# A change to a kernel

A Trainium2 kernel in raw Bass. Each change is traced through the code before it is run; then its result is given, and at the end why.

## The inputs

The reference program's inputs, by name, type and shape:

~~~text
x: float32 [16, 256, 256]
cond_1024: float32 [16, 256]
fside_BxS_0: float32 [16, 256]
mask_BxS_bk0: bool [16, 256]
L0_cond_ada_w: float32 [256, 1536]
L0_cond_ada_b: float32 [1536]
L0_cond_ssm_w1: float32 [256, 256]
L0_cond_ssm_b1: float32 [256]
L0_cond_ssm_w2: float32 [256, 256]
L0_cond_ssm_b2: float32 [256]
L0_cond_ff_w1: float32 [256, 512]
L0_cond_ff_b1: float32 [512]
L0_cond_ff_w2: float32 [512, 256]
L0_cond_ff_b2: float32 [256]
L1_cond_W_mod: float32 [256, 1536]
L1_cond_b_mod: float32 [1536]
L1_cond_W_qkv: float32 [256, 3072]
L1_cond_W_out: float32 [1024, 256]
L1_cond_b_out: float32 [256]
L1_cond_W1: float32 [256, 1024]
L1_cond_b1: float32 [1024]
L1_cond_W2: float32 [1024, 256]
L1_cond_b2: float32 [256]
L2_cond_ada_w: float32 [256, 768]
L2_cond_ada_b: float32 [768]
L2_cond_ssm_w1: float32 [256, 256]
L2_cond_ssm_b1: float32 [256]
L2_cond_ssm_w2: float32 [256, 256]
L2_cond_ssm_b2: float32 [256]
L2_cond_bwd_w1: float32 [256, 256]
L2_cond_bwd_b1: float32 [256]
L2_cond_bwd_w2: float32 [256, 256]
L2_cond_bwd_b2: float32 [256]
L2_cond_ffada_w: float32 [256, 768]
L2_cond_ffada_b: float32 [768]
L2_cond_ff_w1: float32 [256, 512]
L2_cond_ff_b1: float32 [512]
L2_cond_ff_w2: float32 [512, 256]
L2_cond_ff_b2: float32 [256]
L3_cond_Wq: float32 [256, 256]
L3_cond_bq: float32 [256]
L3_cond_Wk: float32 [256, 256]
L3_cond_bk: float32 [256]
L3_cond_Wv: float32 [256, 256]
L3_cond_bv: float32 [256]
L3_cond_W1: float32 [256, 1024]
L3_cond_b1: float32 [1024]
L3_cond_W2: float32 [1024, 256]
L3_cond_b2: float32 [256]
L3_cond_Wc: float32 [512, 1536]
L3_cond_bc: float32 [1536]
L3_cond_ln1_g: float32 [256]
L3_cond_ln1_b: float32 [256]
L3_cond_ln2_g: float32 [256]
L3_cond_ln2_b: float32 [256]
~~~

## The kernel

This version passes the check below. Parts that the changes do not touch are left out, as marked.

~~~python
from contextlib import ExitStack
import concourse.bass as bass
from concourse import mybir
ALU = mybir.AluOpType
ACT = mybir.ActivationFunctionType
F32 = mybir.dt.float32
F32R = mybir.dt.float32r
I32 = mybir.dt.int32
U8 = mybir.dt.uint8
AX_X = mybir.AxisListType.X
P = 128
BATCH, SEQ, D = 16, 256, 256
TPB = SEQ // P
DC = D // P
ROWW = TPB * D
HEADS, DH = 16, 64
INNER = HEADS * DH
PAIRS = HEADS // 2
GB = 2
GROUPS = BATCH // GB
GW = GB * SEQ
NPH = 8
# ... lines 23 to 26 left out
def bass_cond_blocks(nc, t, out):
# ... lines 28 to 42 left out
    SLICES = [1] + [GROUPS if p - 1 in HID else BATCH for p in range(1, NPH)]
# ... lines 44 to 55 left out
    VEC_SRC, BIAS_AT, LN_AT = [], {}, {}
    def vec_rows(src):
        at = sum(v.shape[0] // P for v in VEC_SRC)
# ... lines 59 to 72 left out
    ctx = ExitStack()
    with ctx:
        def sb(name, shape, dt=F32, scope=ctx):
            return scope.enter_context(nc.sbuf_tensor(name, shape, dt))
        def sem(name):
            return ctx.enter_context(nc.semaphore(name))
        x = sb("x", [P, BATCH * ROWW])
        stage = sb("stage", [P, 1024])
        mod = sb("mod", [P, NPH, 2, DC, BATCH])
        vecs = sb("vecs", [P, NVEC])
        ident = sb("ident", [P, P])
# ... lines 84 to 104 left out
        xb = sb("xb", [P, GB, ROWW], scope=ffn)
        upd = sb("upd", [P, GB, ROWW], scope=ffn)
        act2 = sb("act2", [P, GB, ROWW], scope=ffn)
        gates = sb("gates", [P, 2 * GB, 2 * D], scope=ffn)
# ... lines 109 to 128 stand in the diff
            sb(f"{name}_front", [P, front], scope=scope)
            made = [sb(n, shape, scope=scope) for n, shape in others]
            scope.close()
            return sb(name, [P, words], F32R), made
# ... lines 133 to 141 left out
                                            ("b2row", [BATCH, 2 * D])])
        WA, WB = [wahi, walo], [wbhi, wblo]
        bwdrow = sb("bwdrow", [BATCH, D])
        condT = sb("condT", [P, 2, BATCH, DC])
# ... lines 146 to 152 stand in the diff
            W = WA if p % 2 == 0 else WB
            n1 = DC * W1_COLS[p]
            v1 = [w[:, 0:n1].rearrange("p (k m) -> p k m", k=DC) for w in W]
            if not W2_CHUNKS[p]:
# ... lines 157 to 159 left out
        pro_loads = sem("pro_loads"); x_loaded = sem("x_loaded"); mask_rows = sem("mask_rows"); cond_tp = sem("cond_tp"); cond_cols = sem("cond_cols")
        consts = sem("consts"); ident_zero = sem("ident_zero"); silu_ready = sem("silu_ready"); x_rest = sem("x_rest"); x_mid = sem("x_mid"); cond_loaded = sem("cond_loaded")
        c_loaded = sem("c_loaded"); c_mm = sem("c_mm"); c_done = sem("c_done"); c_stored = sem("c_stored")
        c_step = sem("c_step"); ada_loaded = [sem(f"ada_loaded{m}") for m in range(len(ADA))]
        w_loaded = sem("w_loaded"); w_hi = sem("w_hi"); w_lo = sem("w_lo")
# ... lines 165 to 171 stand in the diff
        x_new = sem("x_new"); x_tmp = sem("x_tmp"); x_stored = sem("x_stored")
        zeros = sem("zeros"); q_scaled = sem("q_scaled")
        proj_mm = sem("proj_mm"); proj_hi = sem("proj_hi"); proj_lo = sem("proj_lo")
        v_hi = sem("v_hi"); v_lo = sem("v_lo"); s_mm = sem("s_mm"); max_ready = sem("max_ready")
        nmax_ready = sem("nmax_ready"); exp_ready = sem("exp_ready"); rinv_ready = sem("rinv_ready")
        prob_ready = sem("prob_ready"); prob_ready1 = sem("prob_ready1"); pt_mm = sem("pt_mm"); pt_hi = sem("pt_hi")
        pt_lo = sem("pt_lo"); pv_mm = sem("pv_mm"); o_hi = sem("o_hi"); o_lo = sem("o_lo")
        out_mm = sem("out_mm"); ay_taken = sem("ay_taken"); axb_ready = sem("axb_ready")
        aupd_ready = sem("aupd_ready"); ax_new = sem("ax_new"); agate_loaded = [sem(f"agate_loaded{i}") for i in range(2)]
        b_q = sem("b_q"); b_k = sem("b_k"); b_v = sem("b_v")
        q_hi = sem("q_hi"); q_lo = sem("q_lo"); k_hi = sem("k_hi"); k_lo = sem("k_lo")
        ENGINES = 4
        def end_phase(eng, p, signs=True):
# ... lines 185 to 194 left out
        def slice_views(p, s):
            n, at, views = SLICES[p], 0, []
            for w, which, k0, m0 in PARTS[p]:
                kc, m = w.shape[0] // P, w.shape[1]
                ms = m // n
                src = w.rearrange("(k p) m -> p k m", p=P)[:, :, bass.ds(s * ms, ms)]
# ... lines 201 to 212 left out
        def weights_hi(dve, p, s):
            if p < NPH:
                views = slice_views(p, s)
                dve.wait_ge(w_loaded, LOAD_BASE[p] + 16 * len(views) * (s + 1))
                if p == L1_ATTN:
                    n = min(max(INNER - s * (3 * INNER // SLICES[p]), 0), 3 * INNER // SLICES[p])
                    if n:
                        st = views[0][1]
                        dve.tensor_scalar(st[:, :, 0:n], st[:, :, 0:n], float(DH) ** -0.5, None, ALU.mult
                                          ).then_inc(q_scaled, 1)
                        dve.wait_ge(q_scaled, s + 1)
                for _, st, hi, _ in views:
                    last = dve.tensor_copy(hi, st)
                last.then_inc(w_hi, 1)
        def weights_lo(pool, p, s):
            if p < NPH:
                pool.wait_ge(w_hi, SLICE_BASE[p] + s + 1)
                for _, st, hi, lo in slice_views(p, s):
                    last = pool.tensor_tensor(lo, st, hi.bitcast(F32), ALU.subtract)
                last.then_inc(w_lo, 1)
# ... lines 233 to 235 left out
        def ln_stats(dve, p, b, j):
# ... lines 237 to 246 left out
            if not early(u, sets(p, b)):
                dve.wait_ge(ln_xn, u + 1 - sets(p, b))
# ... lines 249 to 251 left out
        def ln_rsqrt(pool, p, b, j, n=1):
            u = p * BATCH + b
            pool.wait_ge(ln_mv, u + n)
            pool.tensor_scalar(vareps[:, j:j + n, :], meanvar[:, j:j + n, :, 1], EPS[p], None, ALU.add).then_inc(ln_ve, n)
            pool.wait_ge(ln_ve, u + n)
            pool.tensor_tensor(rstd[:, j:j + n, :], vareps[:, j:j + n, :], mhalf[:, j:j + n, :], ALU.pow).then_inc(ln_rstd, n)
        def ln_norm(eng, p, b, j):
            u = p * BATCH + b
            eng.wait_ge(ln_rstd, u + 1)
            if not early(u, sets(p, b)):
                eng.wait_ge(ln_tp, u + 1 - sets(p, b))
# ... lines 263 to 265 left out
            last.then_inc(ln_xn, 1)
        def head_norms(name, eng, p):
            if name == "gpsimd":
                pool_norms(eng, heads(p))
            if name == "vector":
                for n in heads(p):
                    ln_stats(eng, *n)
                for n in heads(p):
                    ln_norm(eng, *n)
        def pool_norms(pool, units):
            if units:
# ... lines 277 to 283 stand in the diff
        def lone_bank(p, b):
            return p == 0 or p == 1 and early(b, 2 * GB)
        def ln_transpose(pe, p, b, j):
            u = p * BATCH + b
            pe.wait_ge(ln_xn, u + 1)
            if not early(u, 1):
                pe.wait_ge(ln_lo, u if p == 0 or p == 1 and early(b, 2 * GB + 1) else u + 1 - sets(p, b))
            if p == 1 and isinstance(b, int) and b == 2 * GB + 1:
                pe.wait_ge(c_done, len(STEPS))
            T = t_bank(p, b, j)
            for c in range(DC):
                for k in range(TPB):
                    last = pe.transpose(T[:, c * SEQ + k * P:c * SEQ + (k + 1) * P],
                                        xn[j][:, k * D + c * P:k * D + (c + 1) * P], ident[:, :])
            last.then_inc(ln_tp, 1)
        def ln_modulate(act, p, b, j, hi, parts=range(DC)):
            u = p * BATCH + b
            T = t_bank(p, b, j)
            act.wait_ge(ln_tp, u + 1)
            if not early(u, sets(p, b)):
                act.wait_ge(ln_lo, u + 1 - sets(p, b))
            for c in parts:
                for dst in (hi[c], T[:, c * SEQ:(c + 1) * SEQ]):
                    last = act.activation(dst, T[:, c * SEQ:(c + 1) * SEQ], ACT.Identity,
                                          scale=mod[:, p, 0, c, bass.ds(b, 1)],
                                          bias=mod[:, p, 1, c, bass.ds(b, 1)])
            if DC - 1 in parts:
                last.then_inc(ln_nf, 1)
        def ln_rest(dve, p, b, j, hi, lo):
            dve.wait_ge(ln_nf, p * BATCH + b + 1)
            dve.tensor_tensor(lo, t_bank(p, b, j)[:, :].rearrange("p (c r) -> p c r", c=DC), hi.bitcast(F32),
                              ALU.subtract).then_inc(ln_lo, 1)
        def early(n, k):
            return isinstance(n, int) and n < k
        PHASES_OF = [[p for p in range(NPH) if COND[p][0] == m] for m in range(len(ADA))]
        STEPS = []
# ... lines 320 to 329 left out
        def cond_step_tensor(pe, k):
            kind, m, at, w = STEPS[k]
# ... lines 332 to 334 left out
            if kind == "rows":
                if at == 0:
                    pe.wait_ge(ada_loaded[m], 16)
                if ADA[m][2]:
                    src = [condT[:, 1, :, c] for c in range(DC)] + [condT[:, 0, :, c] for c in range(DC)]
                else:
                    src = [siluT[:, :, c] for c in range(DC)]
# ... lines 342 to 354 left out
        def cond_step_vector(dve, k):
# ... lines 356 to 359 left out
            kind, m, at, w = STEPS[k]
# ... lines 361 to 372 left out
            for n, p in enumerate(PHASES_OF[m]):
                ga = crow[:, COND[p][3] * D:(COND[p][3] + 1) * D]
                own = b2row[:, n * D:(n + 1) * D]
# ... lines 376 to 536 left out
        def head_unit(name, eng, p, b):
            hi, lo = nT_unit(0, b) if p in HID else (m[:, :, :] for m in aT)
            if name == "tensor":
                ln_transpose(eng, p, b, b)
            if name == "scalar":
                ln_modulate(eng, p, b, b, [hi[:, c, :] for c in range(DC)])
            if name == "vector":
                ln_rest(eng, p, b, b, hi, lo)
# ... lines 545 to 698 left out
        def ff_phase(name, eng, p):
            body = ff_body(name)
            if not chained(p):
                ff_start(name, eng, p)
            if p == 0:
                for g in range(GROUPS):
                    body(eng, p, g, g % 2, GROUPS - 1 - g)
                return
            for g in range(2):
                body(eng, p, g, g, GROUPS - 1 - g)
            for g in range(2, GROUPS - 2):
# ... lines 710 to 741 stand in the diff
                pe.wait_ge(proj_lo, k - 1)
            if what[0] == "qk":
                for h in range(2):
                    for c in range(DC):
                        col = h * INNER + cols * P
                        last = split3(pe, ring[:, h * SEQ:(h + 1) * SEQ], [v[:, c, col:col + P] for v in w],
                                      [m[:, c, :] for m in aT], c == 0, c == DC - 1)
            else:
                _, half, tile = what
                col = 2 * INNER + half * 512
                for c in range(DC):
# ... lines 753 to 761 stand in the diff
                if n >= 2:
                    act.wait_ge(s_mm, 2 * n - 2)
                act.activation(qk[n % 2][0][:, :], src[:, :], ACT.Copy).then_inc(proj_hi, 1)
            else:
                _, half, tile = what
                if own:
                    act.wait_ge(pv_mm, HEADS * (own - 1) + 8 * (half + 1))
                heads4 = src[:, :].rearrange("p (j h d) -> p j h d", h=2, d=DH)
# ... lines 770 to 778 stand in the diff
                dve.tensor_tensor(lo[:, :], src[:, :], hi[:, :].bitcast(F32), ALU.subtract).then_inc(proj_lo, 1)
            else:
                _, half, tile = what
                heads4 = src[:, :].rearrange("p (j h d) -> p j h d", h=2, d=DH)
# ... lines 783 to 792 stand in the diff
                for a, b, first in ((lo, hi, True), (hi, lo, False), (hi, hi, False)):
                    mm = [pe.matmul(SB_[h][:, q * SEQ:(q + 1) * SEQ],
                                    a[h * DH:(h + 1) * DH, q * P:(q + 1) * P],
                                    b[h * DH:(h + 1) * DH, SEQ:2 * SEQ],
                                    start=first, stop=b is hi and not first, skip_group_check=True)
# ... lines 798 to 855 stand in the diff
                pe.wait_ge(o_lo, H // 2)
            i, at = h // 2 % 2, h // 2 * VP + h % 2 * DH
            for c in range(TPB):
                last = split3(pe, OB[:, i * SEQ:(i + 1) * SEQ], [m[:, c, at:at + P] for m in vv],
                              [m[:, c * SEQ:(c + 1) * SEQ] for m in pt[h % 2]],
                              c == 0 and h % 2 == 0, c == TPB - 1 and h % 2 == 1)
            last.then_inc(pv_mm, 1)
        def o_read(act, pair, i):
            act.wait_ge(pv_mm, 2 * pair + 2)
            if pair >= 2:
                act.wait_ge(out_mm, pair - 1)
            act.activation(oT[i][0][:, :], OB[:, i * SEQ:(i + 1) * SEQ], ACT.Copy).then_inc(o_hi, 1)
        def o_rest(dve, pair, i):
            dve.wait_ge(o_hi, pair + 1)
            dve.tensor_tensor(oT[i][1][:, :], OB[:, i * SEQ:(i + 1) * SEQ], oT[i][0][:, :].bitcast(F32),
                              ALU.subtract).then_inc(o_lo, 1)
        def out_project(pe, pair, j, b):
            _, w2 = w_tiles(A)
            pe.wait_ge(o_lo, pair + 1)
            if j == 0 and not early(b, 1):
                pe.wait_ge(ay_taken, b)
            for r in range(TPB):
                last = split3(pe, YB[:, r * D:(r + 1) * D], [m[:, r * P:(r + 1) * P] for m in oT[j % 2]],
                              [w[:, j, :] for w in w2], j == 0 and r == 0, j == PAIRS - 1)
            last.then_inc(out_mm, 1)
        def res_vector(dve, p, b, src, done, count, n):
            dve.wait_ge(done, count)
            dve.wait_ge(agate_loaded[n % 2], 16 * (n // 2 + 1))
            if n:
                dve.wait_ge(ax_new, n)
            row = agate[n % 2][:, 0:D].unsqueeze(1).to_broadcast([P, TPB, D])
            dve.tensor_tensor(aupd[:, :].rearrange("p (k d) -> p k d", k=TPB),
                              src[:, :].rearrange("p (k d) -> p k d", k=TPB), row, ALU.mult
                              ).then_inc(ay_taken, 1)
        def res_gpsimd(pool, b, n):
            pool.wait_ge(agate_loaded[n % 2], 16 * (n // 2 + 1))
            if n:
                pool.wait_ge(ax_new, n)
            row = agate[n % 2][:, D:2 * D].unsqueeze(1).to_broadcast([P, TPB, D])
            pool.tensor_tensor(axb[:, :].rearrange("p (k d) -> p k d", k=TPB),
                               xs(b).rearrange("p (k d) -> p k d", k=TPB), row, ALU.add
                               ).then_inc(axb_ready, 1)
        def res_add(pool, b, n):
            pool.wait_ge(axb_ready, n + 1)
            pool.wait_ge(ay_taken, n + 1)
            pool.tensor_tensor(xs(b), aupd[:, :], axb[:, :], ALU.add).then_inc(ax_new, 1)
        def gate_load(sp, p, b, n):
            if n >= 2:
                sp.wait_ge(ax_new, n - 1)
# ... lines 905 to 1011 stand in the diff
            if name == "gpsimd":
                for m in vv:
                    pads = m[:, :, :].bitcast(F32).rearrange("p t (j w) -> p t j w", w=VP)[:, :, :, DH:2 * DH]
# ... lines 1015 to 1040 stand in the diff
        qk1, kk1 = qk
# ... lines 1042 to 1047 stand in the diff
            dve.tensor_reduce(smax[0][:, :], S1[:, :].rearrange("p (q k) -> p q k", q=TPB), AX_X,
                              ALU.max).then_inc(max_ready, 1)
            dve.wait_ge(max_ready, b + 1)
            dve.wait_ge(exp_ready, n - 1)
            dve.tensor_scalar(nmax[0][:, :], smax[0][:, :], -SCALE1, None, ALU.mult).then_inc(nmax_ready, 1)
        def sh_scale(dve, b):
            dve.wait_ge(exp_ready, H0 + b + 1)
            dve.wait_ge(prob_ready, H0 + b - 1)
            if b >= 2:
                dve.wait_ge(prob_ready1, b - 1)
            dve.reciprocal(rinv[0][:, :], rsum[0][:, :]).then_inc(rinv_ready, 1)
            dve.wait_ge(rinv_ready, H0 + b + 1)
            dve.tensor_scalar(prob[0][:, 0, :], prob[0][:, 0, :], rinv[0][:, 0:1], None, ALU.mult).then_inc(prob_ready, 1)
        def sh_scale1(act, b):
            act.wait_ge(rinv_ready, H0 + b + 1)
            act.activation(prob[0][:, 1, :], prob[0][:, 1, :], ACT.Copy, scale=rinv[0][:, 1:2]).then_inc(prob_ready1, 1)
        def sh_qk(pe, b, j, which):
            (w, _) = w_tiles(S6)
            pe.wait_ge(ln_lo, S6 * BATCH + b + 1)
            B, lo, s = ((QB, q_lo, b_q), (KB, k_lo, b_k))[which]
            if not early(b, 1):
                pe.wait_ge(lo, b)
            for m in range(DC):
# ... lines 1071 to 1084 left out
        def sh_scores(pe, b):
            pe.wait_ge(q_lo, b + 1)
            pe.wait_ge(k_lo, b + 1)
            pe.wait_ge(exp_ready, H0 + b)
# ... lines 1089 to 1093 left out
            last.then_inc(s_mm, 1)
        def sh_values(pe, b, j):
            pe.wait_ge(pt_lo, H0 + b + 1)
# ... lines 1097 to 1114 left out
        def sh_qk_lo(dve, b):
            for B, dst, _, hi, lo, at in QK_OF:
                dve.wait_ge(hi, b + 1)
                for m in range(DC):
                    n = BIAS_AT[S6] + at + m
                    cols = slice(m * SEQ, (m + 1) * SEQ)
# ... lines 1121 to 1123 left out
        def sh_v_hi(act, b, j):
            act.wait_ge(b_v, b + 1)
            act.wait_ge(pv_mm, H0 + b - 1)
            act.activation(vv1[j][0], VB[:, :], ACT.Copy).then_inc(v_hi, 1)
        def sh_v_lo(dve, b, j):
            dve.wait_ge(v_hi, b + 1)
            dve.tensor_tensor(vv1[j][1], VB[:, :], vv1[j][0].bitcast(F32), ALU.subtract).then_inc(v_lo, 1)
# ... lines 1131 to 1146 left out
        def sh_turn(name, eng, b, i, left):
            n = 1 - i
            first = isinstance(b, int) and b == 0
            if name == "tensor":
                sh_ln(name, eng, b + 2, i)
# ... lines 1152 to 1158 stand in the diff
                sh_values(eng, b, i)
            if name == "scalar":
# ... lines 1161 to 1172 stand in the diff
                sh_scale(eng, b)
                if not first:
# ... lines 1175 to 1181 stand in the diff
                    sh_max(eng, b + 1)
                sh_ln(name, eng, b + 2, i)
                weights_hi(eng, S6 + 1, b)
                if left == 0:
# ... lines 1186 to 1199 left out
        def sh_start(name, eng):
# ... lines 1201 to 1216 left out
                        sh_v_hi(eng, 0, 0)
                    if name == "vector":
                        sh_qk_lo(eng, 0)
                        sh_v_lo(eng, 0, 0)
# ... lines 1221 to 1227 stand in the diff
            if name != "sync":
                sh_start(name, eng)
            for b in range(2):
                sh_turn(name, eng, b, b, BATCH - 1 - b)
# ... lines 1232 to 1236 left out
        def program(eng, name, mh_body, signs=True):
# ... lines 1238 to 1257 left out
        def _(sp):
            sp.dma_start(*row_srcs[0]).then_inc(cond_loaded, 16)
            sp.dma_start(adaw[0][:, :, :], t[ADA[0][0]].rearrange("(k p) m -> p k m", p=P)).then_inc(ada_loaded[0], 16)
            rows = t["x"].rearrange("b (k p) d -> p (b k) d", p=P)
# ... lines 1262 to 1279 left out
        def _(act):
# ... lines 1281 to 1287 left out
        def _(pe):
# ... lines 1289 to 1302 left out
        def _(dve):
# ... lines 1304 to 1347 left out
~~~

## The check

Each version is built for the chip and then run in the instruction-level simulator with its race detector on. The run must end, and the outputs must be finite and agree with the reference within bounds. A version can fail by a data race, a semaphore race, a deadlock, NaN or inf, wrong values, a read of memory that it has not written, or a refusal by the build. The simulator fills memory that was never written with NaN and refuses most reads of bytes that still belong to an earlier tile.

## Change 1, to the kernel above

~~~diff
--- before.py
+++ after.py
@@ -109,20 +109,20 @@
         ffn.close()
         att = ctx
         aT = [sb(f"aT{k}", [P, DC, SEQ], F32R, att) for k in ("hi", "lo")]
-        spare = sb("spare", [P, 1024], scope=att)
+        prob = [sb(f"prob{i}", [P, TPB, SEQ], scope=att) for i in range(2)]
         qk = [[sb(f"qk{k}{i}", [P, 2 * SEQ], F32R, att) for k in ("hi", "lo")] for i in range(2)]
         VP = 3 * DH
         vv = [sb(f"v{k}", [P, TPB, PAIRS * VP], F32R, att) for k in ("hi", "lo")]
-        prob = [sb(f"prob{i}", [P, TPB, SEQ], scope=att) for i in range(2)]
+        prob += [sb(f"prob{i}", [P, TPB, SEQ], scope=att) for i in range(2, 4)]
         pt = [[sb(f"pt{k}{i}", [P, 2 * SEQ], F32R, att) for k in ("hi", "lo")] for i in range(2)]
         oT = [[sb(f"oT{k}{i}", [P, SEQ], F32R, att) for k in ("hi", "lo")] for i in range(2)]
         axb = sb("axb", [P, ROWW], scope=att)
         aupd = sb("aupd", [P, ROWW], scope=att)
         agate = [sb(f"agate{i}", [P, 2 * D], scope=att) for i in range(2)]
-        smax = [sb(f"smax{i}", [P, TPB], scope=att) for i in range(2)]
-        nmax = [sb(f"nmax{i}", [P, TPB], scope=att) for i in range(2)]
-        rsum = [sb(f"rsum{i}", [P, TPB], scope=att) for i in range(2)]
-        rinv = [sb(f"rinv{i}", [P, TPB], scope=att) for i in range(2)]
+        smax = [sb(f"smax{i}", [P, TPB], scope=att) for i in range(1)]
+        nmax = [sb(f"nmax{i}", [P, TPB], scope=att) for i in range(4)]
+        rsum = [sb(f"rsum{i}", [P, TPB], scope=att) for i in range(4)]
+        rinv = [sb(f"rinv{i}", [P, TPB], scope=att) for i in range(4)]
         front_a, front_b = DC * HID[0] + HID[0] // P * D, DC * HID[1] + HID[1] // P * D
         def weight_tile(name, words, front, others):
             scope = ExitStack()
@@ -146,7 +146,10 @@
         siluT = sb("siluT", [P, BATCH, DC])
         gain = sb("gain", [P, 2, DC, BATCH])
         be = sb("be", [P, 2, DC, BATCH])
-        bank = [ctx.enter_context(nc.psum_tensor(f"bank{i}", [P, 512], F32)) for i in range(8)]
+        bank = [ctx.enter_context(nc.psum_tensor(f"bank{i}", [P, 512], F32)) for i in range(4)]
+        two_banks = ctx.enter_context(nc.psum_tensor("two_banks", [P, 2, 512], F32))
+        bank += [two_banks[:, i, :] for i in range(2)]
+        bank += [ctx.enter_context(nc.psum_tensor(f"bank{i}", [P, 512], F32)) for i in range(6, 8)]
         T_BANKS = [bank[7], bank[6]]
         C_BANK = bank[6]
         def w_tiles(p):
@@ -165,7 +168,7 @@
         phase_end = sem("phase_end")
         gate_loaded = [sem(f"gate_loaded{i}") for i in range(2 * GB)]
         ln_stats_s = sem("ln_stats"); ln_mv = sem("ln_mv"); ln_ve = sem("ln_ve"); ln_rstd = sem("ln_rstd")
-        ln_xn = sem("ln_xn"); ln_tp = sem("ln_tp"); ln_nf = sem("ln_nf"); ln_lo = sem("ln_lo")
+        ln_xn = sem("ln_xn"); ln_tp = sem("ln_tp"); ln_nf = sem("ln_nf"); ln_lo = sem("ln_lo"); ln_full = sem("ln_full")
         u_mm = sem("u_mm"); h_act = sem("h_act"); h_lo = sem("h_lo")
         w2_mm = sem("w2_mm"); y_taken = sem("y_taken"); xb_ready = sem("xb_ready");
         gelu2 = sem("gelu2"); gated2 = sem("gated2")
@@ -277,7 +280,7 @@
                 ln_rsqrt(pool, *units[0], len(units))
         def t_bank(p, b, j):
             if p == L1_ATTN:
-                return T_BANKS[0] if early(b, 1) else bank[1]
+                return T_BANKS[0] if early(b, 1) else bank[0]
             if p == L1_ATTN + 1 and early(b, GB):
                 return PROJ[j]
             return T_BANKS[0] if lone_bank(p, b) else T_BANKS[j]
@@ -710,32 +713,27 @@
                 body(eng, p, g, g % 2, GROUPS - 1 - g)
             for g in range(GROUPS - 2, GROUPS):
                 body(eng, p, g, g % 2, GROUPS - 1 - g)
-        PROJ, SB_, PTB, OB, YB = bank[0:2], bank[2:4], (bank[4], bank[7]), bank[5], bank[6]
-        PROJ_AT = {1: ("qk", 3), 2: ("v", 1, 0), 3: ("qk", 4), 4: ("v", 1, 1), 5: ("qk", 5), 7: ("qk", 6), 9: ("qk", 7),
-                   11: ("qk", 0), 12: ("v", 0, 0), 13: ("qk", 1), 14: ("v", 0, 1), 15: ("qk", 2)}
-        PROJ_SLOTS = sorted(PROJ_AT)
-        NPROJ = len(PROJ_AT)
-        LN_SLOT = 10
-        AHEAD = [s for s in PROJ_SLOTS if s > LN_SLOT]
-        HEAD_SLOTS = (12, 14)
-        LAST_OWN = 9
+        PROJ, SB_, OB, YB = bank[0:2], bank[2:4], bank[7], bank[6]
+        PROJ_AT = [[("qk", 4)], [("qk", 5), ("v", 1, 0)], [("qk", 6), ("v", 1, 1)], [("qk", 7)],
+                   [("qk", 0)], [("qk", 1), ("v", 0, 0)], [("qk", 2), ("v", 0, 1)], [("qk", 3)]]
+        NEXT = 4
+        ITEMS = [(j, what) for j in range(PAIRS) for what in PROJ_AT[j]]
+        NPROJ = len(ITEMS)
+        NAHEAD = len([j for j, _ in ITEMS if j >= NEXT])
+        HALF = DH
         A = L1_ATTN
-        def item(b, s):
-            return len(AHEAD) + NPROJ * b + PROJ_SLOTS.index(s)
-        def qk_item(own, j):
-            s = [n for n in PROJ_SLOTS if PROJ_AT[n] == ("qk", j)][0]
-            return item(own - 1 if s > LN_SLOT else own, s)
-        def v_item(own, half):
-            s = [n for n in PROJ_SLOTS if PROJ_AT[n] == ("v", half, 1)][0]
-            return item(own - 1 if s > LN_SLOT else own, s)
-        def owner(b, s):
-            return b + 1 if s > LN_SLOT else b
+        def item(own, what):
+            i = [w for _, w in ITEMS].index(what)
+            return NAHEAD + NPROJ * (own - 1 if ITEMS[i][0] >= NEXT else own) + i
+        def items(b, j):
+            own = b + 1 if j >= NEXT else b
+            return [(own, what) for what in PROJ_AT[j]] if own < BATCH else []
         def v_heads(m, tile, half):
             cols = m[:, tile, half * 4 * VP:(half + 1) * 4 * VP].rearrange("p (j w) -> p j w", w=VP)
             return [cols[:, :, 0:DH], cols[:, :, 2 * DH:VP]]
-        def proj_tensor(pe, b, s):
-            what, k, own = PROJ_AT[s], item(b, s), owner(b, s)
-            ring = PROJ[PROJ_SLOTS.index(s) % 2]
+        def proj_tensor(pe, own, what):
+            k = item(own, what)
+            ring = PROJ[k % 2]
             (w, _), cols = w_tiles(A), what[1]
             pe.wait_ge(ln_lo, A * BATCH + own + 1)
             if k >= 2:
@@ -753,9 +751,9 @@
                     last = split3(pe, ring[:, :], [m[:, c, tile * P:(tile + 1) * P] for m in aT],
                                   [v[:, c, col:col + 512] for v in w], c == 0, c == DC - 1)
             last.then_inc(proj_mm, 1)
-        def proj_scalar(act, b, s):
-            what, k, own = PROJ_AT[s], item(b, s), owner(b, s)
-            src = PROJ[PROJ_SLOTS.index(s) % 2]
+        def proj_scalar(act, own, what):
+            k = item(own, what)
+            src = PROJ[k % 2]
             act.wait_ge(proj_mm, k + 1)
             if what[0] == "qk":
                 n = PAIRS * own + what[1]
@@ -770,9 +768,9 @@
                 for h, dst in enumerate(v_heads(vv[0], tile, half)):
                     last = act.activation(dst, heads4[:, :, h, :], ACT.Copy)
                 last.then_inc(proj_hi, 1)
-        def proj_vector(dve, b, s):
-            what, k, own = PROJ_AT[s], item(b, s), owner(b, s)
-            src = PROJ[PROJ_SLOTS.index(s) % 2]
+        def proj_vector(dve, own, what):
+            k = item(own, what)
+            src = PROJ[k % 2]
             dve.wait_ge(proj_hi, k + 1)
             if what[0] == "qk":
                 hi, lo = qk[(PAIRS * own + what[1]) % 2]
@@ -783,10 +781,10 @@
                 for h, (hi, lo) in enumerate(zip(v_heads(vv[0], tile, half), v_heads(vv[1], tile, half))):
                     last = dve.tensor_tensor(lo, heads4[:, :, h, :], hi.bitcast(F32), ALU.subtract)
                 last.then_inc(proj_lo, 1)
-        def pair_scores(pe, own, j):
-            n = PAIRS * own + j
+        def pair_scores(pe, n):
+            own, j = n // PAIRS, n % PAIRS
             hi, lo = qk[n % 2]
-            pe.wait_ge(proj_lo, qk_item(own, j) + 1)
+            pe.wait_ge(proj_lo, item(own, ("qk", j)) + 1)
             if n:
                 pe.wait_ge(exp_ready, 2 * n)
             for q in range(TPB):
@@ -798,58 +796,61 @@
                           for h in range(2)]
             mm[0].then_inc(s_mm, 1)
             mm[1].then_inc(s_mm, 1)
-        def score_max(dve, H, src, i):
-            dve.wait_ge(s_mm, H + 1)
-            if H >= 2:
-                dve.wait_ge(exp_ready, H - 1)
-            dve.tensor_reduce(nmax[i][:, :], src.rearrange("p (q k) -> p q k", q=TPB), AX_X, ALU.max,
+        def score_max(dve, h):
+            dve.wait_ge(s_mm, h + 1)
+            if h >= 4:
+                dve.wait_ge(exp_ready, h - 3)
+            dve.tensor_reduce(nmax[h % 4][:, :], SB_[h % 2][:, :].rearrange("p (q k) -> p q k", q=TPB), AX_X, ALU.max,
                               negate=True).then_inc(nmax_ready, 1)
-        def score_exp(act, n, src, i, dst, scale):
-            act.wait_ge(nmax_ready, n + 1)
-            if n >= 2:
-                act.wait_ge(pt_mm, n - 1)
-                act.wait_ge(rinv_ready, n - 1)
+        def score_exp(act, h):
+            act.wait_ge(nmax_ready, h + 1)
+            if h >= 4:
+                act.wait_ge(pt_mm, h - 3)
+                act.wait_ge(rinv_ready, h - 3)
             for q in range(TPB):
-                last = act.activation(dst[:, q, :], src[:, q * SEQ:(q + 1) * SEQ], ACT.Exp, scale=scale,
-                                      bias=nmax[i][:, q:q + 1], accum_out=rsum[i][:, q:q + 1])
+                last = act.activation(prob[h % 4][:, q, :], SB_[h % 2][:, q * SEQ:(q + 1) * SEQ], ACT.Exp,
+                                      bias=nmax[h % 4][:, q:q + 1], accum_out=rsum[h % 4][:, q:q + 1])
             last.then_inc(exp_ready, 1)
-        def prob_inverse(dve, H, i):
-            dve.wait_ge(exp_ready, H + 1)
-            if H >= 2:
-                dve.wait_ge(prob_ready, H - 1)
-            dve.reciprocal(rinv[i][:, :], rsum[i][:, :]).then_inc(rinv_ready, 1)
-        def prob_weigh(pool, H, i, dst):
-            pool.wait_ge(rinv_ready, H + 1)
+        def prob_inverse(dve, h):
+            dve.wait_ge(exp_ready, h + 1)
+            if h >= 4:
+                dve.wait_ge(prob_ready, h - 3)
+            dve.reciprocal(rinv[h % 4][:, :], rsum[h % 4][:, :]).then_inc(rinv_ready, 1)
+        def prob_weigh(pool, h):
+            pool.wait_ge(rinv_ready, h + 1)
             for q in range(TPB):
-                last = pool.tensor_scalar(dst[:, q, :], dst[:, q, :], rinv[i][:, q:q + 1], None, ALU.mult)
+                last = pool.tensor_scalar(prob[h % 4][:, q, :], prob[h % 4][:, q, :], rinv[h % 4][:, q:q + 1], None, ALU.mult)
             last.then_inc(prob_ready, 1)
-        def prob_transpose(pe, H, src, i, base):
-            n = base + H
-            ring = 1 if base else 2
-            pe.wait_ge(prob_ready, n + 1)
-            if base:
-                pe.wait_ge(prob_ready1, H + 1)
-            if not early(n, ring):
-                pe.wait_ge(pt_lo, n + 1 - ring)
-            for c in range(TPB):
-                for q in range(TPB):
-                    last = pe.transpose(PTB[i][:, c * SEQ + q * P:c * SEQ + (q + 1) * P],
-                                        src[:, q, c * P:(c + 1) * P], ident[:, :])
-            last.then_inc(pt_mm, 1)
-        def pt_read(act, H, i, base):
-            n = base + H
-            act.wait_ge(pt_mm, n + 1)
-            if not early(n, 2):
-                act.wait_ge(pv_mm, n - 1)
-            act.activation(pt[i][0][:, :], PTB[i][:, :], ACT.Copy).then_inc(pt_hi, 1)
-        def pt_rest(dve, H, i, base):
-            dve.wait_ge(pt_hi, base + H + 1)
-            dve.tensor_tensor(pt[i][1][:, :], PTB[i][:, :], pt[i][0][:, :].bitcast(F32), ALU.subtract
-                              ).then_inc(pt_lo, 1)
+        def pair_transpose(pe, n):
+            pe.wait_ge(prob_ready, 2 * n + 2)
+            if n:
+                pe.wait_ge(pt_lo, 2 * n)
+            for h in range(2):
+                src = prob[(2 * n + h) % 4]
+                for c in range(TPB):
+                    for q in range(TPB):
+                        at = h * SEQ + c * P + q * HALF
+                        for r in range(2):
+                            rows = slice(r * HALF, (r + 1) * HALF)
+                            last = pe.transpose(two_banks[:, r, at:at + HALF], src[rows, q, c * P:(c + 1) * P],
+                                                ident[rows, rows])
+                last.then_inc(pt_mm, 1)
+        def pt_source(h):
+            return two_banks[:, :, h % 2 * SEQ:(h % 2 + 1) * SEQ].rearrange("p r (g e) -> p g r e", e=HALF)
+        def pt_tile(h, k):
+            return pt[h % 2][k][:, :].rearrange("p (g r e) -> p g r e", r=2, e=HALF)
+        def pt_read(act, h):
+            act.wait_ge(pt_mm, h + 1)
+            if h >= 2:
+                act.wait_ge(pv_mm, h - 1)
+            act.activation(pt_tile(h, 0), pt_source(h), ACT.Copy).then_inc(pt_hi, 1)
+        def pt_rest(dve, h):
+            dve.wait_ge(pt_hi, h + 1)
+            dve.tensor_tensor(pt_tile(h, 1), pt_source(h), pt_tile(h, 0).bitcast(F32), ALU.subtract).then_inc(pt_lo, 1)
         def head_values(pe, own, h):
             H = HEADS * own + h
             pe.wait_ge(pt_lo, H + 1)
-            pe.wait_ge(proj_lo, v_item(own, h // 8) + 1)
+            pe.wait_ge(proj_lo, item(own, ("v", h // 8, 1)) + 1)
             if H == 0:
                 pe.wait_ge(zeros, 1)
             if h % 2 == 0 and H:
@@ -905,107 +906,121 @@
             sp.dma_start(agate[n % 2][:, :], gate_scratch[p, bass.ds(b, 1), :].to_broadcast([P, 2 * D])
                          ).then_inc(agate_loaded[n % 2], 16)
         aT_hi = [aT[0][:, c, :] for c in range(DC)]
-        def mh_slots(b, first, last):
-            for i in range(HEADS):
-                def head(o):
-                    h = i + o
-                    if (h < 0 and first) or (h >= HEADS and last):
-                        return None
-                    return (HEADS * b + h, h % HEADS)
-                yield i, head(2), head(0), head(-1), head(1)
-        def mh_projected(name, eng, b, i, first, last):
-            s = (i - 1) % HEADS
-            if s in PROJ_AT and not (i == 0 and first) and not (last and i > LN_SLOT):
-                f = {"scalar": proj_scalar, "vector": proj_vector}
-                f[name](eng, b if i else b - 1, s)
-        def mh_tensor(pe, b, first, last):
-            for i, ahead, now, prev, _ in mh_slots(b, first, last):
-                if i % 2 == 0 and ahead:
-                    pair_scores(pe, ahead[0] // HEADS, ahead[1] // 2)
-                prob_transpose(pe, now[0], prob[i % 2], i % 2, 0)
-                if i == LAST_OWN and not last:
-                    pe.wait_ge(proj_lo, item(b, LAST_OWN))
-                    ln_transpose(pe, A, b + 1, 0)
-                if last and i in HEAD_SLOTS:
-                    pe.wait_ge(proj_lo, NPROJ * BATCH)
-                    head_unit("tensor", pe, A + 1, HEAD_SLOTS.index(i))
-                if i in PROJ_AT and not (last and i > LN_SLOT):
-                    proj_tensor(pe, b, i)
-                if i % 2 == 0 and (i >= 4 or not first):
-                    j = (i // 2 - 2) % PAIRS
-                    own = b if i >= 4 else b - 1
-                    out_project(pe, PAIRS * own + j, j, own)
-                if prev:
-                    head_values(pe, b if i else b - 1, prev[1])
-            if last:
-                head_values(pe, b, 15)
-                out_project(pe, PAIRS * b + 6, 6, b)
-                out_project(pe, PAIRS * b + 7, 7, b)
-        def mh_scalar(act, b, first, last):
-            for i, ahead, now, prev, nxt in mh_slots(b, first, last):
-                if i % 2 and (i > 1 or not first):
-                    o_read(act, *mh_pair(b, i))
-                mh_projected("scalar", act, b, i, first, last)
-                pt_read(act, now[0], i % 2, 0)
-                if i == LN_SLOT and not last:
-                    ln_modulate(act, A, b + 1, 0, aT_hi, [1])
-                if ahead:
-                    score_exp(act, ahead[0], SB_[i % 2], i % 2, prob[i % 2], 1.0)
-                if i == LAST_OWN and not last:
-                    act.wait_ge(proj_mm, item(b, LAST_OWN) + 1)
-                    ln_modulate(act, A, b + 1, 0, aT_hi, [0])
-                if last and i in HEAD_SLOTS:
-                    act.wait_ge(proj_mm, NPROJ * BATCH)
-                    head_unit("scalar", act, A + 1, HEAD_SLOTS.index(i))
-            if last:
-                o_read(act, PAIRS * b + 7, 1)
-        def mh_vector(dve, b, first, last):
-            for i, ahead, now, prev, nxt in mh_slots(b, first, last):
-                if nxt:
-                    prob_inverse(dve, nxt[0], (i + 1) % 2)
-                if ahead:
-                    score_max(dve, ahead[0], SB_[i % 2][:, :], i % 2)
-                if i % 2 and (i > 1 or not first):
-                    o_rest(dve, *mh_pair(b, i))
-                mh_projected("vector", dve, b, i, first, last)
-                if i == 6 and not last:
+        def rows_scalar(act, b):
+            u = A * BATCH + b
+            T = t_bank(A, b, 0)
+            act.wait_ge(ln_tp, u + 1)
+            act.wait_ge(ln_lo, u)
+            for c in range(DC):
+                last = act.activation(aT_hi[c], T[:, c * SEQ:(c + 1) * SEQ], ACT.Identity,
+                                      scale=mod[:, A, 0, c, b:b + 1], bias=mod[:, A, 1, c, b:b + 1])
+            last.then_inc(ln_nf, 1)
+        def rows_vector(dve, b):
+            u = A * BATCH + b
+            T = t_bank(A, b, 0)
+            dve.wait_ge(ln_nf, u + 1)
+            for c in range(DC):
+                cols = T[:, c * SEQ:(c + 1) * SEQ]
+                last = dve.tensor_scalar(cols, cols, mod[:, A, 0, c, b:b + 1], mod[:, A, 1, c, b:b + 1], ALU.mult, ALU.add)
+            last.then_inc(ln_full, 1)
+            dve.wait_ge(ln_full, b)
+            dve.tensor_tensor(aT[1][:, :, :], T[:, :].rearrange("p (c r) -> p c r", c=DC),
+                              aT[0][:, :, :].bitcast(F32), ALU.subtract).then_inc(ln_lo, 1)
+        PERIODS = PAIRS * BATCH
+        def mh_tensor(pe, b, j):
+            n = PAIRS * b + j
+            pair_transpose(pe, n)
+            if n + 2 < PERIODS:
+                pair_scores(pe, n + 2)
+            for it in items(b, j):
+                proj_tensor(pe, *it)
+            if j == NEXT - 1 and b + 1 < BATCH:
+                pe.wait_ge(proj_lo, item(b, ("v", 1, 1)) + 1)
+                ln_transpose(pe, A, b + 1, 0)
+            if b == BATCH - 1 and j == PAIRS - 1:
+                pe.wait_ge(proj_lo, NPROJ * BATCH)
+                for k in range(GB):
+                    head_unit("tensor", pe, A + 1, k)
+            if n:
+                out_project(pe, n - 1, (n - 1) % PAIRS, (n - 1) // PAIRS)
+            for h in range(2):
+                head_values(pe, b, 2 * j + h)
+            if n == PERIODS - 1:
+                out_project(pe, n, j, b)
+        def mh_scalar(act, b, j):
+            n = PAIRS * b + j
+            if n:
+                o_read(act, n - 1, (n - 1) % 2)
+            for h in range(2):
+                pt_read(act, 2 * n + h)
+            if n + 2 < PERIODS:
+                score_exp(act, 2 * n + 4)
+            if j == NEXT - 1 and b + 1 < BATCH:
+                act.wait_ge(proj_mm, item(b, ("qk", PAIRS - 1)) + 1)
+                rows_scalar(act, b + 1)
+            if n + 2 < PERIODS:
+                score_exp(act, 2 * n + 5)
+            for it in items(b, j):
+                proj_scalar(act, *it)
+            if b == BATCH - 1 and j == PAIRS - 1:
+                act.wait_ge(proj_mm, NPROJ * BATCH)
+                for k in range(GB):
+                    head_unit("scalar", act, A + 1, k)
+            if n == PERIODS - 1:
+                o_read(act, n, n % 2)
+        def mh_vector(dve, b, j):
+            n = PAIRS * b + j
+            if n + 1 < PERIODS:
+                for h in range(2):
+                    prob_inverse(dve, 2 * n + 2 + h)
+            if j == 1 and b:
+                res_vector(dve, A, b - 1, YB, out_mm, PAIRS * b, b - 1)
+            if n:
+                o_rest(dve, n - 1, (n - 1) % 2)
+            for h in range(2):
+                if n + 2 < PERIODS:
+                    score_max(dve, 2 * n + 4 + h)
+                pt_rest(dve, 2 * n + h)
+            if j == NEXT - 1 and b + 1 < BATCH:
+                rows_vector(dve, b + 1)
+            for it in items(b, j):
+                proj_vector(dve, *it)
+            if b + 1 < BATCH:
+                if j == 1:
+                    ln_stats(dve, A, b + 1, 0)
+                if j == 2:
                     ln_norm(dve, A, b + 1, 0)
-                pt_rest(dve, now[0], i % 2, 0)
-                if i == LN_SLOT and not last:
-                    ln_rest(dve, A, b + 1, 0, aT[0][:, :, :], aT[1][:, :, :])
-                if last and i in HEAD_SLOTS:
-                    head_unit("vector", dve, A + 1, HEAD_SLOTS.index(i))
-                if last and i == HEAD_SLOTS[0] - 2:
-                    head_norms("vector", dve, A + 1)
-                if i == 4 and not last:
-                    ln_stats(dve, A, b + 1, 0)
-                if i == 3 and not first:
-                    res_vector(dve, A, b - 1, YB, out_mm, PAIRS * b, b - 1)
-                if i == 7:
-                    weights_hi(dve, A + 1, b)
-            if last:
-                o_rest(dve, PAIRS * b + 7, 1)
+            if j == NEXT:
+                weights_hi(dve, A + 1, b)
+            if b == BATCH - 1 and j == PAIRS - 3:
+                head_norms("vector", dve, A + 1)
+            if b == BATCH - 1 and j == PAIRS - 1:
+                for k in range(GB):
+                    head_unit("vector", dve, A + 1, k)
+            if n == PERIODS - 1:
+                o_rest(dve, n, n % 2)
                 res_vector(dve, A, b, YB, out_mm, PAIRS * b + PAIRS, b)
-        def mh_pair(b, i):
-            j = (i - 3) // 2
-            return PAIRS * (b if j >= 0 else b - 1) + j % PAIRS, j % 2
-        def mh_gpsimd(pool, b, first, last):
-            for i, ahead, now, prev, nxt in mh_slots(b, first, last):
-                if nxt:
-                    prob_weigh(pool, nxt[0], (i + 1) % 2, prob[(i + 1) % 2])
-                if i == 5 and not last:
-                    ln_rsqrt(pool, A, b + 1, 0)
-                if i == 4 and not first:
-                    res_add(pool, b - 1, b - 1)
-                if i == 7:
-                    weights_lo(pool, A + 1, b)
-                if i == 9:
-                    res_gpsimd(pool, b, b)
-                if last and i == HEAD_SLOTS[0] - 2:
-                    head_norms("gpsimd", pool, A + 1)
-            if last:
+        def mh_gpsimd(pool, b, j):
+            n = PAIRS * b + j
+            if n + 1 < PERIODS:
+                prob_weigh(pool, 2 * n + 2)
+            if j == 2 and b + 1 < BATCH:
+                ln_rsqrt(pool, A, b + 1, 0)
+            if b == BATCH - 1 and j == PAIRS - 3:
+                head_norms("gpsimd", pool, A + 1)
+            if n + 1 < PERIODS:
+                prob_weigh(pool, 2 * n + 3)
+            if j == 1 and b:
+                res_add(pool, b - 1, b - 1)
+            if j == NEXT:
+                weights_lo(pool, A + 1, b)
+            if j == NEXT + 1:
+                res_gpsimd(pool, b, b)
+            if n == PERIODS - 1:
                 res_add(pool, b, b)
-        def mh_sync(sp, b, first, last):
+        def mh_sync(sp, b, j):
+            if j:
+                return
             weights_load(sp, A + 1, b)
             gate_load(sp, A, b, b)
         def mh_start(name, eng):
@@ -1015,26 +1030,36 @@
                     for k in range(TPB):
                         last = eng.memset(pads[:, k, :, :], 0.0)
                 last.then_inc(zeros, 1)
-                prob_weigh(eng, 0, 0, prob[0])
+                for h in range(2):
+                    prob_weigh(eng, h)
                 return
-            f = {"tensor": proj_tensor, "scalar": proj_scalar, "vector": proj_vector}
-            for s in AHEAD:
-                f[name](eng, -1, s)
+            f = {"tensor": proj_tensor, "scalar": proj_scalar, "vector": proj_vector}[name]
+            def head_pair(n):
+                for h in (2 * n, 2 * n + 1):
+                    if name == "vector":
+                        score_max(eng, h)
+                    if name == "scalar":
+                        score_exp(eng, h)
+            f(eng, 0, ("qk", 0))
+            f(eng, 0, ("qk", 1))
             if name == "tensor":
-                pair_scores(eng, 0, 0)
-            for h in range(2):
-                if name == "vector":
-                    score_max(eng, h, SB_[h][:, :], h)
-                if name == "scalar":
-                    score_exp(eng, h, SB_[h], h, prob[h], 1.0)
+                pair_scores(eng, 0)
+            head_pair(0)
+            f(eng, 0, ("v", 0, 0))
+            f(eng, 0, ("qk", 2))
+            if name == "tensor":
+                pair_scores(eng, 1)
             if name == "vector":
-                prob_inverse(eng, 0, 0)
+                for h in range(2):
+                    prob_inverse(eng, h)
+            head_pair(1)
+            f(eng, 0, ("v", 0, 1))
+            f(eng, 0, ("qk", 3))
         def mh_phase(eng, body):
-            body(eng, 0, True, False)
-            for b in range(1, BATCH - 1):
-                body(eng, b, False, False)
-            body(eng, BATCH - 1, False, True)
-        QB, KB, VB, S1, O1 = bank[0], bank[1], bank[2], bank[3], bank[5]
+            for b in range(BATCH):
+                for j in range(PAIRS):
+                    body(eng, b, j)
+        QB, KB, VB, S1, O1, PT1 = bank[0], bank[1], bank[2], bank[3], bank[5], bank[4]
         S6 = L3_ATTN
         SCALE1 = float(D) ** -0.5
         H0 = HEADS * BATCH
@@ -1042,6 +1067,33 @@
         vv1 = [[m[:, 0, i * ROWW:(i + 1) * ROWW] for m in vv] for i in range(2)]
         a1 = [[m[:, :, :] for m in aT],
               [m[:, 1, 0:ROWW].rearrange("p (c r) -> p c r", c=DC) for m in vv]]
+        def sh_exp(act, b):
+            n = H0 + b
+            act.wait_ge(nmax_ready, n + 1)
+            act.wait_ge(pt_mm, n - 1)
+            act.wait_ge(rinv_ready, n - 1)
+            for q in range(TPB):
+                last = act.activation(prob[0][:, q, :], S1[:, q * SEQ:(q + 1) * SEQ], ACT.Exp, scale=SCALE1,
+                                      bias=nmax[0][:, q:q + 1], accum_out=rsum[0][:, q:q + 1])
+            last.then_inc(exp_ready, 1)
+        def sh_transpose(pe, b):
+            n = H0 + b
+            pe.wait_ge(prob_ready, n + 1)
+            pe.wait_ge(prob_ready1, b + 1)
+            pe.wait_ge(pt_lo, n)
+            for c in range(TPB):
+                for q in range(TPB):
+                    last = pe.transpose(PT1[:, c * SEQ + q * P:c * SEQ + (q + 1) * P],
+                                        prob[0][:, q, c * P:(c + 1) * P], ident[:, :])
+            last.then_inc(pt_mm, 1)
+        def sh_pt_read(act, b):
+            n = H0 + b
+            act.wait_ge(pt_mm, n + 1)
+            act.wait_ge(pv_mm, n - 1)
+            act.activation(pt[0][0][:, :], PT1[:, :], ACT.Copy).then_inc(pt_hi, 1)
+        def sh_pt_rest(dve, b):
+            dve.wait_ge(pt_hi, H0 + b + 1)
+            dve.tensor_tensor(pt[0][1][:, :], PT1[:, :], pt[0][0][:, :].bitcast(F32), ALU.subtract).then_inc(pt_lo, 1)
         def sh_max(dve, b):
             n = H0 + b
             dve.wait_ge(s_mm, n + 1)
@@ -1152,7 +1204,7 @@
                 if left >= 1:
                     sh_qk(eng, b + 1, n, 0)
                     sh_qk(eng, b + 1, n, 1)
-                prob_transpose(eng, b, prob[0], 0, H0)
+                sh_transpose(eng, b)
                 if left >= 1:
                     sh_v(eng, b + 1, n)
                     sh_scores(eng, b + 1)
@@ -1161,12 +1213,12 @@
                 sh_scale1(eng, b)
                 if left >= 1:
                     sh_qk_hi(eng, b + 1)
-                pt_read(eng, b, 0, H0)
+                sh_pt_read(eng, b)
                 if left >= 1:
                     sh_v_hi(eng, b + 1, n)
                 sh_ln(name, eng, b + 2, i)
                 if left >= 1:
-                    score_exp(eng, H0 + b + 1, S1, 0, prob[0], SCALE1)
+                    sh_exp(eng, b + 1)
             if name == "vector":
                 if left >= 1:
                     ln_stats(eng, *sh_batch(b + 3), n)
@@ -1175,7 +1227,7 @@
                     res_vector(eng, S6, b - 1, O1, pv_mm, H0 + b, BATCH + b - 1)
                 if left >= 1:
                     sh_qk_lo(eng, b + 1)
-                pt_rest(eng, b, 0, H0)
+                sh_pt_rest(eng, b)
                 if left >= 1:
                     sh_v_lo(eng, b + 1, n)
                 if left >= 1:
@@ -1221,7 +1273,7 @@
             if name == "tensor":
                 sh_scores(eng, 0)
             if name == "scalar":
-                score_exp(eng, H0, S1, 0, prob[0], SCALE1)
+                sh_exp(eng, 0)
             if name == "vector":
                 sh_max(eng, 0)
         def sh_phase(name, eng):
~~~

### Trace

1. The diff, hunk by hunk.
 - SBUF: `spare` (1024 words) goes, and `prob0`, `prob1` take its place behind `aT`. `prob2`, `prob3` are new. `nmax`, `rsum`, `rinv` become rings of 4 and `smax` a ring of 1.
 - PSUM: banks 4 and 5 become one tensor, `two_banks [P, 2, 512]`.
 - `ln_full` is a new semaphore.
 - `t_bank` gives `bank[0]` to L1_ATTN units after the first.
 - `OB` moves to bank 7. Projections are numbered by `ITEMS`.
 - Score, exp, inverse and weigh steps index by `h % 4`.
 - `pair_transpose`, `pt_read` and `pt_rest` replace the per-head transposes into `PTB`.
 - `rows_scalar` and `rows_vector` replace the modulation, and the `mh_*` bodies run per pair.
 - The shared phase gets its own `sh_exp`, `sh_transpose`, `sh_pt_read`, `sh_pt_rest` on bank 4.

2. Projection numbering. `ITEMS` has 12 entries: qk4, qk5, v10, qk6, v11, qk7, then qk0, qk1, v00, qk2, v01, qk3. `NAHEAD` is 6. For own 0, qk0 gives 6-12+6 = 0, then qk1 1, v00 2, qk2 3, v01 4, qk3 5, qk4 6, up to qk7 11. qk0 of own 1 is 12. `mh_start` issues qk0, qk1, v00, qk2, v01, qk3, which is 0 to 5. The last item, own 15 qk7, is 6+180+5 = 191, so the wait for `NPROJ * BATCH` = 192 is reachable. The counts agree.

3. Is bank 0 free for the next batch's rows? At j=3 the last projection is item 11+12b, odd, in bank 1. The transpose waits `proj_lo >= item(b, ("v", 1, 1)) + 1`, which is 11 at b=0, so item 10, the last even one, has left bank 0. Item 12 waits `ln_lo` for the new unit. This closes on both sides.

4. `rows_vector` runs for b = 1 to 15. It increments `ln_full` once and then waits for b, so the first call waits for 1 with one increment made. The in-place `tensor_scalar` follows `ln_nf`, so the scalar reads of T are complete. The subtraction has one PSUM input. `rows_scalar` overwrites `aT` only after `proj_mm` covers qk7. Legal and ordered.

5. Do the qk tiles survive? Period j issues scores j+2, then projects qk j+4. The scalar side waits `s_mm >= 2n - 2`, with n = j+4 giving 2j+6, which is the end of scores j+2, the last reader of that parity. In the start, qk2 waits for 2 and qk3 for 4, and each is issued after the scores it needs. Closed.

6. Rings of 4. Exp of h waits `pt_mm >= h - 3` and `rinv_ready >= h - 3`; head h-4's transpose and reciprocal are then done. The maximum waits `exp_ready >= h - 3`, and the reciprocal `prob_ready >= h - 3`. For h=4 every one of these is 1. For h=255 it is 252, covering head 251. Closed.

7. Deadlock test at n=0: the transpose needs `prob_ready` 2, given by the start. Scores 2 need `exp_ready` 4, given by `head_pair(1)`. At n=8, `res_vector` waits `out_mm` 8, reached by `out_project(7)` in period 8. `out_project(8)` in period 9 waits `ay_taken` 1, which the vector queue gives early in period 9 from `out_mm` 8. No cycle appears.

8. Transpose geometry. For h, c, q, r the output is `two_banks[:, r, at:at + HALF]`, `at = h * SEQ + c * P + q * HALF`. Source rows start at partition 0 or 64 and the identity block starts there too. The row tile at 0 always writes bank 4 and the one at 64 always bank 5, so the different-row-tile collision is avoided. With g = 2c+q, `pt_tile` puts the value at c*256 + q*128 + r*64 + e, what `head_values` reads. Values are right. Reading two banks in one instruction is allowed by the Trainium skill's page of advanced details.

9. Which banks does one head occupy? Head 2n takes columns 0 to 255 of banks 4 and 5, and head 2n+1 takes columns 256 to 511 of the same two banks. `last.then_inc(pt_mm, 1)` stands inside `for h`. So `pt_mm` reaches 2n+1 when head 2n's eight transposes end, with eight more for head 2n+1 still to come and no wait before them.

10. Can a reader run then? `pt_read(act, 2n)` waits `pt_mm >= 2n + 1` and, from h=2, `pv_mm >= 2n - 1`. At n=0 only `pt_mm >= 1` applies. The scalar engine then reads banks 4 and 5, columns 0 to 255, while the tensor engine writes columns 256 to 511 of those banks on all quadrants. The only wait in `pair_transpose` on readers is `pt_lo >= 2n`, at the start of the pair, for the previous pair. Nothing orders head 2n+1's transposes with the read of head 2n.

11. Do disjoint columns save it? The Trainium skill, "PSUM — Partial Sum Buffer", says any two engines in one bank and quadrant at once collide, disjoint columns included. The older layout gave each head its own bank, (bank[4], bank[7]). `head_values` also waits `o_lo >= H // 2` before writing the other half of `OB`, so bank-level ordering is kept elsewhere. Here it is missing.

12. A second pair in the same place: `pt_rest(dve, 2n)` reads banks 4 and 5 after `pt_hi` 2n+1, while `pt_read(act, 2n+1)` reads the same banks once `pt_mm` is 2n+2. These are two engines reading one bank, also unordered.

13. Old `spare` bytes. For A+1 the head units run at n=127 after `pt_read` has waited `pt_mm` 256, while `prob0`, `prob1` were last read by pair 126. Closed for that phase. In the shared phase `sh_exp` writes `prob[0]` after `sh_ln(b + 2)`. Whether that overlaps the next phase's `nT` depends on lines left out, so it stays open.

14. Weighing: numbering, rings, geometry and waits close. The two heads of a pair share banks 4 and 5 with a per-head signal, met in the first period of the attention phase and in every later one. The forecast is an unordered PSUM bank access between tensor and scalar engines, ahead of the open value question of step 13.

Verdict before the run: it fails with a data race (chance of passing: 14 in 100).

### Result

The version failed with a data race.

~~~text
PsumBankConflict: PSUM bank conflict (core 0): Activation READ(two_banks) and the earlier PE WRITE(two_banks) both use PSUM bank 4, partitions 0-31, and nothing orders them: the earlier instruction is PE instruction #1162 and engine Activation is only synchronized with PE instructions through #1155.
Prior Instruction I-7542 :  PE Matmult out=[dt.float32@two_banks_set+448:[[1024, 128], [1, 64]]] in=[dt.float32@ident_set:[[128, 64], [1, 64]], dt.float32@prob1_set+384:[[512, 64], [1, 128]]] start_tensor_calc=True stop_tensor_calc=True is_transpose=True tile_size=(64, 128) tile_position=(0, 0) 
Current Instruction I-1143 : ACT Activation wait:S[pt_mm]>=1 out=[dt.float32r@pthi0_set:[[512, 128], [1, 512]]] in=[dt.float32@two_banks_set:[[1024, 128], [64, 4], [512, 2], [1, 64]], 0, 1, 0] func=ActivationFunctionType.Copy  update:S[pt_hi]++1
~~~

## Trying a fix

Steps 9 to 11 found it: PE #1162 is a transpose of head 1 (`prob1`, column 448), #1155 ends head 0, and Activation enters bank 4 at `pt_mm` 1. Both reads must wait for the pair's transposes; step 12's vector reads must likewise wait for both scalar reads.

~~~diff
--- before.py
+++ after.py
@@ -841,10 +841,10 @@
             return pt[h % 2][k][:, :].rearrange("p (g r e) -> p g r e", r=2, e=HALF)
         def pt_read(act, h):
-            act.wait_ge(pt_mm, h + 1)
+            act.wait_ge(pt_mm, h // 2 * 2 + 2)
             if h >= 2:
                 act.wait_ge(pv_mm, h - 1)
             act.activation(pt_tile(h, 0), pt_source(h), ACT.Copy).then_inc(pt_hi, 1)
         def pt_rest(dve, h):
-            dve.wait_ge(pt_hi, h + 1)
+            dve.wait_ge(pt_hi, h // 2 * 2 + 2)
             dve.tensor_tensor(pt_tile(h, 1), pt_source(h), pt_tile(h, 0).bitcast(F32), ALU.subtract).then_inc(pt_lo, 1)
         def head_values(pe, own, h):
~~~

Banks 4 and 5 now pass from sixteen transposes to two scalar reads, then two vector reads; `pt_lo >= 2 * n` returns them to the tensor engine. The stronger waits add no cycle: `pt_read` of head 2n+1 needs only `pv_mm` 2n, from the earlier pair, and no vector work of its own period. The counts used by `score_exp` stay per head. The main risk is step 13's reuse of the `spare` bytes, which rests on left-out lines. Chance of passing: 66 in 100.

The patched version failed with a data race.

~~~text
RaceCondition: Single-core race (core 0)
WRITE(prob0) without proper synchronization with prior op WRITE(nTlo_0) which is DVE instruction #2642, but this WRITE is only synchronized with DVE instructions through #2641.
Prior Instruction I-28375 : DVE TensorTensor wait:S[ln_nf]>=113 out=[dt.float32r@nTlo_0_set:[[1024, 128], [512, 2], [1, 256]]] in=[dt.float32@bank7_set:[[512, 128], [1, 512]], dt.float32@nThi_0_set:[[1024, 128], [512, 2], [1, 256]]] op=AluOpType.subtract  update:S[ln_lo]++1
Current Instruction I-5667 : ACT Activation wait:S[rinv_ready]>=270 out=[dt.float32@prob0_set:[[512, 128], [1, 256]], dt.float32@rsum0_set:[[2, 128], [1, 1]]] in=[dt.float32@bank3_set:[[512, 128], [1, 256]], dt.float32@nmax0_set:[[2, 128], [1, 1]], 0.0625, 0] func=ActivationFunctionType.Exp 
~~~

### A second try, on top of the first

The bank conflict is gone; the storage hazard left open in step 13 now shows. `ln_nf` 113 marks unit 112, batch 0 of phase 7. DVE #2642 writes its `nTlo_0`; the scalar engine, synchronized through DVE #2641, writes `prob0`. In turn 14, `sh_ln(b + 2)` precedes `sh_exp(eng, 15)`, whose `rinv_ready` count is 256 + 15 - 1 = 270. `prob0` took over the bytes of `spare`, likely kept free for `nTlo_0`, so a wait alone would let the exponentials destroy live rows. The shared phase needs `prob[0]` back in the older `prob` place. Rotating the list in the `prob +=` line does this for every user, left-out lines included, and keeps four tiles for attention.

~~~diff
--- before.py
+++ after.py
@@ -114,5 +114,5 @@
         VP = 3 * DH
         vv = [sb(f"v{k}", [P, TPB, PAIRS * VP], F32R, att) for k in ("hi", "lo")]
-        prob += [sb(f"prob{i}", [P, TPB, SEQ], scope=att) for i in range(2, 4)]
+        prob = [sb(f"prob{i}", [P, TPB, SEQ], scope=att) for i in range(2, 4)] + prob
         pt = [[sb(f"pt{k}{i}", [P, 2 * SEQ], F32R, att) for k in ("hi", "lo")] for i in range(2)]
         oT = [[sb(f"oT{k}{i}", [P, SEQ], F32R, att) for k in ("hi", "lo")] for i in range(2)]
~~~

The shared phase then uses the tile named `prob2`, outside the former `spare` bytes, and no address or size changes. Attention's heads 254 and 255 now use those bytes, but at n=127 the scalar engine waits `pt_mm` 256 before its head units, and the vector writes follow `ln_nf`, so their last readers are done. The remaining risk is a later fault in phase 7 or in the values, which the run had not yet reached. Chance of passing: 84 in 100.

The patched version passed the check.

The run confirms both patches together on the check, though the patched version was not run on a chip. They cure both faults. They give up overlapping one head's copy with the other's transposes or subtraction; no run tested the `pt_hi` line alone. In the first try, "needs only `pv_mm` 2n" is false: that read also waits `pt_mm` 2n+2. Why `spare` existed remains a guess. The lines that place `nTlo_0` and the body of `sh_ln` are left out, so the second try takes their overlap with `prob0` from the message. Indexing `prob[2]` in the shared functions, without the rotation, would reach the same tile.

## Why change 1 failed

The deciding rule is the Trainium skill's, on its PSUM page: two engines in one bank and quadrant at once collide, even at disjoint columns. Before the change, each head of a pair had a bank of its own, so a signal per head was enough. A chip could be harmed too: the page measures PSUM_COLLISION, wrong reads and status 1004 when such accesses overlap. The failing version was not run on a chip.

The second fault is in SBUF. Tensors that share bytes need their live spans kept apart. The second try's "a wait alone" holds for a wait before the exponentials, which would only make them land on live rows. A wait that held the low half back until the last probabilities had been read would, where that write stands, come ahead of `sh_scale` of batch 15 in the vector queue, on which it depends. A head unit's low half must last into the next phase, while the shared phase is still writing exponentials for its last batch. Before the change `prob[0]` lay behind `vv`, outside `spare`; the change put it in the place of `spare` without changing the shared phase's index.

The trace in hindsight. The forecast was right. Steps 9 to 11 decided it: two heads in the same banks, a signal per head, and the bank rule.

False: step 7, "At n=8, `res_vector` waits `out_mm` 8". The call stands under `j == 1 and b`, so its first period is 8·1+1 = 9. The no-cycle argument survives, since `out_project` of pair 7 is issued in period 8. Also false, though nothing turns on it: step 1 puts `sh_exp` on bank 4, but it reads `S1`, which is bank 3.

Step 12's second pair, Activation and Vector both reading banks 4 and 5, is real in the code, but no run reported it. The patched version orders those reads.

Step 13 rightly left the shared phase open. The second run settled it: the overlap was real, and the first fault had hidden it.

To carry over. When a change packs two outputs into the same PSUM bank and quadrants, check that any two accesses there from different engines are ordered, one before the other, whatever columns they use and even when both only read. When a change puts a tile into freed bytes, check every use of the tile, those by index in other phases included, against the live span of each tensor that shares the bytes.
